# A change to a kernel

A Trainium2 kernel in raw Bass. Each change is traced through the code before it is run; then its result is given, and at the end why.

## The inputs

The reference program's inputs, by name, type and shape:

~~~text
x: float32 [1250, 768]
src: int32 [20000]
dst: int32 [20000]
edge_type_8: int32 [20000]
edge_weight: float32 [20000]
L0_gnn_W1: float32 [768, 2048]
L0_gnn_att_src1: float32 [4, 512]
L0_gnn_att_dst1: float32 [4, 512]
L0_gnn_b1: float32 [2048]
L0_gnn_W2: float32 [2048, 768]
L0_gnn_att_src2: float32 [1, 768]
L0_gnn_att_dst2: float32 [1, 768]
L0_gnn_b2: float32 [768]
L1_gnn_W1: float32 [8, 768, 768]
L1_gnn_root1: float32 [768, 768]
L1_gnn_b1: float32 [768]
L1_gnn_W2: float32 [8, 768, 768]
L1_gnn_root2: float32 [768, 768]
L1_gnn_b2: float32 [768]
L2_gnn_Wd: float32 [768, 24]
L2_gnn_bd: float32 [24]
L2_gnn_Wu: float32 [24, 768]
L2_gnn_bu: float32 [768]
L2_gnn_W1: float32 [768, 256]
L2_gnn_b1: float32 [256]
L2_gnn_W2: float32 [256, 768]
L2_gnn_b2: float32 [768]
L3_gnn_W: float32 [64, 64]
L3_gnn_attn_l: float32 [1, 12, 64]
L3_gnn_attn_r: float32 [1, 12, 64]
L3_gnn_W_res: float32 [64, 64]
~~~

## The kernel

This version passes the check below. Parts that the changes do not touch are left out, as marked.

~~~python
from contextlib import ExitStack
import concourse.bass as bass
from concourse import mybir
F32 = mybir.dt.float32
F32R = mybir.dt.float32r
BF16 = mybir.dt.bfloat16
F16 = mybir.dt.float16
I32 = mybir.dt.int32
ALU = mybir.AluOpType
ACT = mybir.ActivationFunctionType
AX_X = mybir.AxisListType.X
P = 125
NEVER = 30000.0
class Chain:
# ... lines 15 to 25 left out
        self.before = self.base + self.k
        self.base, self.k = self.before + i * per, 0
    def end(self, trips, per):
        assert self.k == per, f"{self.k} signals an iteration, not {per}"
        self.base, self.k = self.before + trips * per, 0
def build(nc, a, out):
    N, D = a["x"].shape
    E, = a["src"].shape
    NT = N // P
    KD = D // 128
    HD = D // 2
# ... lines 37 to 44 left out
    assert TAIL
    U = 4
    WIN = 32
    NW = 4 * NT
    CT = 4 * WIN
    NB = NW
    FC = R + 4
    MOST = NW * -(-ET // U)
    assert ET + U - 1 <= EP
# ... lines 54 to 63 left out
    assert NPASS >= GT * (HB + OVER + NT)
    DUMMY = (NPASS + GT) * 128
    assert HIDE % 2 == 0
    assert RA * 2 * NT % 4 == 0
    H0, C0 = a["L0_gnn_att_src1"].shape
    KC0 = C0 // 128
    _, H3, C3 = a["L3_gnn_attn_l"].shape
    BOT = a["L2_gnn_Wd"].shape[1]
    G2 = a["L2_gnn_W1"].shape[1]
    KG2 = G2 // 128
# ... lines 74 to 82 left out
    with ExitStack() as ctx:
        def sb(name, shape, dt=F32):
            return ctx.enter_context(nc.sbuf_tensor(name, shape, dt))
        def sem(name):
            return ctx.enter_context(nc.semaphore(name))
        def dram(name, shape, dt=F32):
            return nc.dram_tensor(name, shape, dt).ap()
        bank = [ctx.enter_context(nc.psum_tensor(f"bank{i}", [128, 512], F32)) for i in range(8)]
# ... lines 91 to 106 left out
        assert (NPASS + GT) * 4 <= 9 * EP
        order = edges[:, 0:(NPASS + GT) * 4].rearrange("p (t f) -> p t f", f=4)
        IDX_AT, DST_AT, W_AT = range(3)
        order_idx = order.bitcast(I32)
        idx_slot = sb("idx_slot", [128, GT], I32)
        w_slot = sb("w_slot", [128, GT])
        place_slot = sb("place_slot", [128, GT], I32)
        row_slot = sb("row_slot", [128, GT, 4])
        inv_count = sb("inv_count", [WIN, NW, R])
        dinv_win = sb("dinv_win", [WIN, NW])
        dinv = sb("dinv", [P, NT])
        stats = sb("stats", [P, NT, 2, 6])
        moments = sb("moments", [P, NT, 2])
        rstd = sb("rstd", [P, NT])
        node = N // P * D
        fixed = 2 * node + KD * N
        REST = 26300
        XW = -(-KD * N // 16) * 16
        def placed(name, at, *shape, dt=F32R):
            n = 1
            for k in shape:
                n *= k
            assert at % 16 == 0
            with nc.sbuf_tensor(name + "_before", [128, at], F32), nc.sbuf_tensor(name, [128, n], dt) as t:
                v = t[:, :]
            names = "abcd"[:len(shape)]
            return v.rearrange(f"p ({' '.join(names)}) -> p {' '.join(names)}", **dict(zip(names, shape)))
        xT_hi = placed("xT_hi", 2 * node, KD, N)
        xT_lo = placed("xT_lo", 2 * node + XW, KD, N)
        w_at = 2 * (node + XW)
        HW = KD * HD
        w_hi = placed("w_hi", w_at, 2, KD, HD)
        w_lo = placed("w_lo", w_at + 2 * HW, 2, KD, HD)
        w_raw = placed("w_raw", w_at + 4 * HW, 2, KD, HD, dt=F32)
        HR = GT // 2
        pick = placed("pick", GT * D, GT, P + 3)[:, :, 0:P]
        row_lo = placed("row_lo", GT * D + GT * 128, HR, D)
        assert GT * D + GT * 128 + HR * D <= node
        lo_more = placed("lo_more", w_at + 6 * HW, HR, D)
        row_hi = placed("row_hi", w_at + 6 * HW + HR * D, HR, D)
        hi_more = placed("hi_more", w_at + 5 * HW, HR, D)
# ... lines 148 to 153 stand in the diff
            for k in shape:
                n *= k
            if dt in (BF16, F16):
                n //= 2
            v = arena[0:parts, at:at + n]
            if dt != F32:
                v = v.bitcast(dt)
            names = "abcd"[:len(shape)]
            if len(shape) > 1:
                v = v.rearrange(f"p ({' '.join(names)}) -> p {' '.join(names)}", **dict(zip(names, shape)))
            return v
        node_a = cut(0, NT, D, parts=P)
        node_b = cut(node, NT, D, parts=P)
        xT = cut(2 * node, KD, N)
        rest = fixed
        mask = cut(rest, NT, N, parts=P)
        at = rest + NT * N
        raw = cut(at, 4, 2, 128, dt=I32)
        rows = cut(at + 1024, 4, 2, 128)
        dst_low = cut(at + 2048, 2, 128)
        diags = cut(at + 2304, 4, 128)
        iota_half = cut(at + 2816, N, dt=F16)
        at += 2816 + N
        span = cut(at, 4)
        touch = cut(at + 4, 4, ET, parts=NB)
        reach = cut(at + 4 + 4 * ET, 8, parts=NB)
        tri = cut(at + 12 + 4 * ET, NW, parts=NB)
        starts = cut(at + 12 + 4 * ET + NW, NW + 4, parts=1)
        bounds = cut(at + 16 + 4 * ET + 2 * NW, 2, NB, parts=1)
        assert at + 16 + 4 * ET + 2 * NW + 2 * NB <= rest + NT * N + 4 * N
        above = cut(0, BINS + 1, EP, dt=BF16)
        at = (BINS + 1) * EP // 2 + 1
        rank = cut(at, BINS, EP)
        at += BINS * EP
        hot_bin = cut(at, BINS, EP, dt=BF16)
        at += BINS * EP // 2
        earlier = cut(at, EP, dt=BF16)
        later = cut(at + EP // 2, EP, dt=BF16, parts=EP - 128)
# ... lines 192 to 208 left out
        assert at <= node, at
        FILL = -(-(NPASS + GT + 1) // 4)
        filling = cut((BINS + 1) * EP // 2 + 1 + BINS * EP, FILL, 4)
        assert FILL * 4 <= BINS * EP // 2
        COLS = 4 * FILL
        assert 128 * COLS * COLS < 2 ** 24
        feat = cut(node, EP, FC, dt=BF16)
        hot_src = cut(node + EP * FC // 2, U, N, dt=BF16)
        ct = cut(node + EP * FC // 2 + U * N // 2, 2, NT, CT, parts=P)
        assert EP * FC // 2 + U * N // 2 + 2 * NT * CT <= NT * C0 + 2 * C0
        at = rest + NT * N
# ... lines 220 to 223 left out
        wt = cut(at + 4 * N + KD * C0, 2, NT, CT, parts=P)
        combos = cut(at + 4 * N + KD * C0 + 2 * NT * CT, U, 4, WIN, dt=BF16)
        assert 2 * NT * CT + U * 2 * WIN <= KC0 * D
        hT = cut(at + 4 * N + 2 * KD * C0, 2, KC0, P)
        at += 4 * N + 2 * KD * C0 + 2 * KC0 * P
        s_row = cut(at, N, parts=P)
        ln_row = cut(at, N, parts=P)
        own_far = cut(at - 4 * P, 2, P, parts=P)
        own_ln = cut(at - 2 * P, 2, P, parts=P)
        s_diag = cut(at + N, 2, P + 3, parts=P)[:, :, 0:P]
        assert at + N + 256 <= rest + REST, at + N + 256 - rest
        h_head = cut(node, NT, C0, parts=P)
        hidden = cut(node + NT * C0, 2, C0, parts=P)
        att_rows = cut(node + NT * C0 + 2 * C0, 2, C0, parts=P)
        b1_row = cut(node + NT * C0 + 4 * C0, C0, parts=P)
        wide_rows = cut(rest + NT * N + 4 * N, 2, D, parts=P)
        b2_row = cut(rest + NT * N + 4 * N + 2 * D, D, parts=P)
        x_slot = cut(rest + NT * N + 4 * N + 3 * D, 2, D, parts=P)
        logit_out = cut(2 * node, 2, D, parts=P)
        res3 = cut(rest + NT * N, NT, D, parts=P)
        score3 = cut(2 * node, 4, N, parts=P)
        turned3 = cut(2 * node + 4 * N, 2, NT, P, parts=P)
        assert 6 * N <= KD * N
        al3 = cut(rest + NT * N + node, 2, NT, H3, parts=P)
        att3 = cut(rest + NT * N + node + 2 * NT * H3, 2, D, parts=P)
        w3 = cut(rest + NT * N + node + 2 * NT * H3 + 2 * D, 2, 128)
        w3T = cut(rest + NT * N + node + 2 * NT * H3 + 2 * D + 256, 2, 128)
        scratch3 = cut(rest + NT * N + node + 2 * NT * H3 + 2 * D + 512, D, parts=P)
        s_row3 = cut(rest + NT * N + node + 2 * NT * H3, 2, N, parts=P)
        s_low3 = cut(rest + NT * N + node + 2 * NT * H3 + 2 * N, 2, N, parts=P)
        s_diag3 = cut(rest + NT * N + node + 2 * NT * H3 + 4 * N, 4, P + 3, parts=P)[:, :, 0:P]
        s_row_low = iota_row[0:P, 0:N]
        low = sb("low", [P, 4])
        den = sb("den", [P, 4])
        rden = sb("rden", [P, 4])
        al_s = sb("al_s", [P, NT])
        al_d = sb("al_d", [P, NT])
        gathered = cut(0, GT, D)
        bias_row = cut(0, D, parts=P)
        y_stage = cut(w_at + 6 * HW, 4, HD, parts=P)
        wd = cut(rest, KD, BOT)
        wu = cut(rest + 256, D, parts=BOT)
        bd_col = cut(rest + 256 + D, 1, parts=BOT)
        bu_row = cut(rest + 260 + D, D, parts=P)
# ... lines 268 to 274 stand in the diff
        gb2_row = cut(rest + KG2 * D + KG2 * N, D, parts=P)
        wadj = cut(w_at, NT, NT, CT, parts=P)
# ... lines 277 to 286 stand in the diff
        y_late = dram("y_late", [(R - RA) * N, D])
        order_d = dram("order_d", [128 * COLS, 4])
        x_d = dram("x_d", [N, D])
        wadj_d = dram("wadj_d", [NT, P, NT * CT])
        dinv_d = dram("dinv_d", [N, 1])
        consts = sem("consts")
        phase_end, gate = sem("phase_end"), sem("gate")
        loaded = sem("loaded")
        dve_step = sem("dve_step")
        rows_ready, diag_ready, spans_spread = sem("rows_ready"), sem("diag_ready"), sem("spans_spread")
        reach_ready, table_made, table_ready = sem("reach_ready"), sem("table_made"), sem("table_ready")
        edges_turned, edges_taken = sem("edges_turned"), sem("edges_taken")
        hot_ready = [sem(f"hot_ready{i}") for i in range(U)]
        hot_used = [sem(f"hot_used{i}") for i in range(U)]
        window_counted, count_taken, weight_taken = sem("window_counted"), sem("count_taken"), sem("weight_taken")
        tile_turned, tile_taken = sem("tile_turned"), sem("tile_taken")
        wadj_stored, wadj_loaded = [sem(f"wadj_stored{i}") for i in range(2)], sem("wadj_loaded")
        inv_ready, inv_stored = sem("inv_ready"), sem("inv_stored")
        dinv_ready, dinv_stored, dinv_loaded = sem("dinv_ready"), sem("dinv_stored"), sem("dinv_loaded")
        pool_step, w_landed = sem("pool_step"), sem("w_landed")
        piece_made, piece_taken = sem("piece_made"), sem("piece_taken")
        score_masked, weight_made = sem("score_masked"), sem("weight_made")
        score_turned, turned_taken = sem("score_turned"), sem("turned_taken")
        agg_made, agg_taken = sem("agg_made"), sem("agg_taken")
        elu_in, elu_exp, hidden_ready = sem("elu_in"), sem("elu_exp"), sem("hidden_ready")
        hidden_turned, hT_ready, part_made, part_taken = sem("hidden_turned"), sem("hT_ready"), sem("part_made"), sem("part_taken")
        h_made, h_ready = sem("h_made"), sem("h_ready")
        diag_made, s_spread, s_row_ready = sem("diag_made"), sem("s_spread"), sem("s_row_ready")
        w3_cleared, w3_loaded, w3_turned, w3T_ready = sem("w3_cleared"), sem("w3_loaded"), sem("w3_turned"), sem("w3T_ready")
        iota_ready, bias_loaded = sem("iota_ready"), sem("bias_loaded")
        far_marked, ln_taken, own_shifted, own_ready = sem("far_marked"), sem("ln_taken"), sem("own_shifted"), sem("own_ready")
        acc_cleared, ln_shifted, own_counted, ln_out = sem("acc_cleared"), sem("ln_shifted"), sem("own_counted"), sem("ln_out")
        mask_stored, mask_loaded = [sem(f"mask_stored{i}") for i in range(2)], sem("mask_loaded")
        f_made, f_taken, r_taken = sem("f_made"), sem("f_taken"), sem("r_taken")
        t_made, t_taken = sem("t_made"), sem("t_taken")
        w_in_loaded, w_out_loaded = sem("w_in_loaded"), sem("w_out_loaded")
        att_loaded, b1_loaded = sem("att_loaded"), sem("b1_loaded")
        x_loaded = [sem(f"x_loaded{i}") for i in range(2)]
        x_used = sem("x_used")
        bulk_loaded = sem("bulk_loaded")
        raw_loaded = [sem(f"raw_loaded{i}") for i in range(2)]
        w_ready, prod_made, prod_taken = sem("w_ready"), sem("prod_made"), sem("prod_taken")
        piece_high = sem("piece_high")
        y_stored = [sem(f"y_stored{i}") for i in range(4)]
        row_landed = [sem(f"row_landed{i}") for i in range(GT)]
        idx_ready, high_ready, tile_ready, slot_used = sem("idx_ready"), sem("high_ready"), sem("tile_ready"), sem("slot_used")
        root_made, row_turned, turned_high, turned_low = sem("root_made"), sem("row_turned"), sem("turned_high"), sem("turned_low")
        sum_made, sum_taken = sem("sum_made"), sem("sum_taken")
        group_taken, acc_loaded, acc_ready, x_saved = sem("group_taken"), sem("acc_loaded"), sem("acc_ready"), [sem(f"x_saved{i}") for i in range(2)]
        edge_ready, keys_ready, above_ready = sem("edge_ready"), sem("keys_ready"), sem("above_ready")
        sums_made, sums_taken, bins_ready = sem("sums_made"), sem("sums_taken"), sem("bins_ready")
        held_made, held_taken, first_ready = sem("held_made"), sem("held_taken"), sem("first_ready")
# ... lines 339 to 344 stand in the diff
        ln_done = sem("ln_done")
        def spread(v, n):
            return v.partition_broadcast(n)
        def settle(eng):
            eng.sem_inc(gate, 1)
        phases = {}
        def next_phase(eng):
            n = phases[eng] = phases.get(eng, 0) + 1
            eng.drain().then_inc(phase_end, 1)
            eng.wait_ge(phase_end, 5 * n)
        def arrive(eng):
            phases[eng] = phases.get(eng, 0) + 1
            eng.drain().then_inc(phase_end, 1)
        def unit(u):
            return u + 1 + PRE
        def piece(u, c):
            return 3 * u + c + 1 + 3 * PRE
        counts = {}
        def tick(name, by=1):
            counts[name] = counts.get(name, 0) + by
            return counts[name]
        TURNS = [(0, 4), (4, KD - 4)]
        def pe_turn(pe, name, src, kd):
            for k in range(kd):
                for c, (t0, nt) in enumerate(PARTS):
                    q = tick(name) - 1
                    if q >= 6:
                        pe.wait_ge(piece_taken, q - 5)
                    for t in range(nt):
                        ins = pe.transpose(bank[q % 6][:, t * P:(t + 1) * P], src[:, t0 + t, k * 128:(k + 1) * 128], ident[0:P, 0:P])
                    ins.then_inc(piece_made, 1)
        def act_turn(act, name, dst, kd, done=None):
            for k in range(kd):
                for c, (t0, nt) in enumerate(PARTS):
                    q = tick(name) - 1
                    act.wait_ge(piece_made, q + 1)
                    act.copy(dst[:, k, t0 * P:(t0 + nt) * P], bank[q % 6][:, 0:nt * P]).then_inc(done or piece_taken, 1)
        def dve_turn_low(dve, c):
            for q in range(3 * KD):
                k, (t0, nt) = q // 3, PARTS[q % 3]
                v = slice(t0 * P, (t0 + nt) * P)
                dve.wait_ge(piece_high, 3 * KD * c + q + 1)
                b = (3 * KD * (c + 1) + q) % 6
                dve.tensor_tensor(xT_lo[:, k, v], bank[b][:, 0:nt * P], xT_hi[:, k, v].bitcast(F32), op=ALU.subtract).then_inc(piece_taken, 1)
# ... lines 389 to 391 left out
        def dve_norm(dve, chain, t, to):
# ... lines 393 to 399 left out
            for d in range(NT):
                dve.tensor_scalar(to[:, d], t[:, d], moments[:, d, 0:1], rstd[:, d:d + 1], op0=ALU.subtract, op1=ALU.mult).then_inc(ln_done, 1)
# ... lines 402 to 404 left out
        def act_units(act, uh, sc, tsc, elu):
            for s in range(0, NT + 3):
# ... lines 407 to 410 left out
                if elu and 0 <= s - 3:
# ... lines 412 to 417 left out
                    act.copy(hT[:, d % 2].rearrange("p k n -> p (k n)"), bank[5][:, 0:KC0 * P]).then_inc(hT_ready, 1)
# ... lines 419 to 438 left out
        def dve_units(dve, chain, uh, sc, srow, leave, late, part, before=None):
# ... lines 440 to 455 left out
        def dve_unit_mask(dve, chain, u, lag, d, sc, mask_row, srow, srow_low, ald, between=None):
# ... lines 457 to 465 left out
        def pe_unit_turn(pe, u, sc):
            pe.wait_ge(weight_made, unit(u))
            for c, (t0, nt) in enumerate(PARTS):
# ... lines 469 to 472 left out
        def act_unit_take(act, u, tsc):
            act.wait_ge(agg_made, unit(u - 2))
            for c, (t0, nt) in enumerate(PARTS):
                act.wait_ge(score_turned, piece(u, c))
                act.copy(tsc[:, t0:t0 + nt], bank[c][0:P, 0:nt * P].rearrange("p (t n) -> p t n", n=P)).then_inc(turned_taken, 1)
        def pe_unit_sum(pe, u, tsc, banks, feats):
            pe.wait_ge(agg_taken, unit(u - 2))
            for c, (t0, nt) in enumerate(PARTS):
# ... lines 481 to 486 left out
        def dve_unit_rden(dve, chain, u, d):
            dve.wait_ge(agg_made, unit(u))
            q = slice(d % 4, d % 4 + 1)
# ... lines 490 to 498 left out
        def act_spread(act, v, c, b0, srow, low):
            t0, nt = PARTS[c]
            act.wait_ge(s_spread, unit(v + (t0 + nt - 1)))
            w = slice(t0 * P, (t0 + nt) * P)
            act.copy(srow[:, w], bank[b0 + c][0:P, 0:nt * P])
# ... lines 504 to 515 left out
        def entries(engine, at, n, low, high, why=None):
# ... lines 517 to 576 left out
        def make_tile(dve, k, before, free, dst, w, hi, lo):
# ... lines 578 to 581 left out
            dve.scalar_tensor_tensor(lo, gathered[:, k], w, hi.bitcast(F32), op0=ALU.mult, op1=ALU.subtract).then_inc(tile_ready, 1)
# ... lines 583 to 596 left out
        def sum_dve(dve, c, take, between):
# ... lines 598 to 607 left out
            with dve.Fori(0, runs[0]) as j:
                first = nc.s_assert_within(j * 3 + (TILE_OF + HIDE), HIDE, HIDE + 3 * OVER - 3,
                                           skip_runtime_bounds_check_because="there are at most OVER such bodies")
                owner = nc.values_load_multi_w_load_instructions(
                    table[0:1, bass.ds(first, 3)], engines=[mybir.EngineType.DVE], min_val=0, max_val=NT - 1,
                    skip_runtime_bounds_check_because="a sum of NT - 1 comparisons")[1]
# ... lines 614 to 624 left out
            for d in range(NT):
# ... lines 626 to 628 left out
                if d:
                    dve.wait_ge(sum_made, c * NT + d)
                    take(d - 1)
                between(d)
            dve.wait_ge(sum_made, (c + 1) * NT)
            take(NT - 1)
        def pe_tile(pe, k, at, hi, lo, first, last):
            for i, rows in enumerate((hi, lo)):
# ... lines 637 to 648 left out
        def pe_root(pe, d):
            v = slice(d * P, (d + 1) * P)
# ... lines 651 to 654 left out
        def sum_pe(pe, c, between):
# ... lines 656 to 668 left out
            for d in range(NT):
# ... lines 670 to 675 left out
                ins.then_inc(sum_made, 1)
                if d + 2 < NT:
                    if d:
                        pe.wait_ge(sum_taken, c * NT + d)
# ... lines 680 to 683 left out
        def _(sp):
# ... lines 685 to 688 left out
            for i, v in enumerate([a["dst"], a["src"], a["edge_type_8"], a["edge_weight"]]):
# ... lines 690 to 764 left out
            sp.dma_start(wadj.rearrange("p d s c -> p d (s c)"), wadj_d.rearrange("d p c -> p d c")).then_inc(wadj_loaded, 16)
# ... lines 766 to 771 left out
            for i, w in enumerate((a["L3_gnn_W"], a["L3_gnn_W_res"])):
# ... lines 773 to 783 left out
        def _(pool):
# ... lines 785 to 829 left out
            for i, n in enumerate((128, EP - 128)):
                pool.tensor_tensor(tile_bins[0:n, i, 0:BINS], tile_sums[0:n, i, 0:BINS], tile_sums[0:n, i, 1:BINS + 1], op=ALU.subtract).then_inc(bins_ready, 1)
            pool.wait_ge(held_taken, 1)
            for i, per in enumerate((256, GT * 128)):
                v = slice(i * NT, (i + 1) * NT)
# ... lines 835 to 856 left out
            step(pool.tensor_tensor(hot_bin, above[:, 0:BINS], above[:, 1:BINS + 1], op=ALU.subtract))
# ... lines 858 to 917 left out
            place_rows(NG - 1, slice((NG - 1) * GT, NG * GT), None)
# ... lines 919 to 921 left out
            for c in range(2):
# ... lines 923 to 926 left out
                else:
                    pool.wait_ge(sum_made, NT)
                    pool.dma_start(w_raw[:, 1], W[0].rearrange("(k p) c -> p k c", p=128)[:, :, HD:D]).then_inc(raw_loaded[1], 16)
                    pool.wait_ge(sum_taken, NT)
# ... lines 931 to 954 left out
                assert m == 2 * R + 2
# ... lines 956 to 965 left out
        def _(act):
# ... lines 967 to 983 left out
            for w in range(NW + 3):
# ... lines 985 to 990 left out
                if w < NW:
# ... lines 992 to 994 left out
                    for c, (t0, nt) in enumerate(PARTS):
                        act.copy(ct[:, d % 2, t0:t0 + nt, WIN * i:WIN * (i + 1)],
                                 bank[3 * (w % 2) + c][0:P, 0:nt * CT].rearrange("p (t q c) -> p t q c", t=nt, q=4)[:, :, 0]).then_inc(count_taken, 1)
                if w >= 4 and i < 3:
                    t0, nt = PARTS[i]
                    act.wait_ge(tile_turned, 3 * (d - 1) + i + 1)
                    act.copy(mask[:, d - 1, t0 * P:(t0 + nt) * P], bank[6][0:P, 0:nt * P]).then_inc(tile_taken, 1)
                    if i == 2:
                        act_logs(d - 1)
                if w == 3:
                    act.wait_ge(sums_made, 1)
                    act.copy(tile_sums[:, 0, 0:BINS + 1], bank[6][:, 0:BINS + 1]).then_inc(sums_taken, 1)
                    act.copy(tile_sums[0:EP - 128, 1, 0:BINS + 1], bank[6][0:EP - 128, 32:33 + BINS]).then_inc(sums_taken, 1)
                if w == 7:
                    act.wait_ge(held_made, 1)
                    act.copy(held[:, 0:BINS], bank[6][:, 0:BINS]).then_inc(held_taken, 1)
# ... lines 1011 to 1018 left out
            with act.Fori(0, H0) as h:
                for n in range(NT):
# ... lines 1021 to 1023 left out
                    act.copy(h_head[:, n], bank[5 + n % 2][0:P, 0:C0]).then_inc(h_ready, 1)
# ... lines 1025 to 1028 left out
            act_s_row(act, H0, s_row)
            act_units(act, H0, score, turned_score, False)
            act_sqrt(act, "sqrt_act", rstd[:])
            next_phase(act)
            for c in range(2):
                if c == 0:
                    act_turn(act, "turn_act", xT_hi, KD, piece_high)
                def leave(r, h, n):
                    i = (h * NT + n) % 4
                    act.wait_ge(prod_made, unit(r * (2 * NT) + (c * R * 2 + h) * NT + n))
                    act.wait_ge(y_stored[i], (r * 5 + (c * 5 * R + (h * NT + n) // 4 + 1)) * 16)
                    act.copy(y_stage[:, i], bank[i][0:P, 0:HD]).then_inc(prod_taken, 1)
                with act.Fori(0, RA) as r:
                    for h in range(2):
                        for n in range(NT):
                            leave(r, h, n)
                past = bodies_before(mybir.EngineType.Activation, c)
                for q in range(LATE):
                    leave(RA + q // (2 * NT), q // NT % 2, q % NT)
                    if q >= LAG - 1:
                        for p in range(2 * (q - LAG) + HR if q >= LAG else 0, min(2 * (q - LAG) + HR + 2, 2 * HIDE)):
                            hidden_act(act, p, past)
                def turn_high(e):
                    for b, (k, nk) in enumerate(TURNS):
                        act.wait_ge(row_turned, 2 * e + b + 1)
                        act.activation(xT_hi[:, k:k + nk, e * P:(e + 1) * P], bank[4 + b][:, 0:nk * P].rearrange("p (k n) -> p k n", k=nk), ACT.Relu).then_inc(turned_high, 1)
                def between_act(d):
                    if c == 0:
                        for e in range(max(d - 2, 0), NT if d == NT - 1 else d - 1):
                            turn_high(e)
                act.wait_ge(w_ready, unit((c + 1) * (R + 1) * 2 - 1))
                sum_act(act, c, between_act)
                if c == 1:
                    act_sqrt(act, "sqrt_act", rstd[:])
            next_phase(act)
            act_turn(act, "turn_act", xT, KD)
            act.wait_ge(bulk_loaded, 16 * 7)
            for c, (t0, nt) in enumerate(PARTS):
# ... lines 1067 to 1072 stand in the diff
            next_phase(act)
            act_turn(act, "turn_act", xT, KD)
            act.wait_ge(w3_turned, 1)
            act.copy(w3T.rearrange("p a b -> p (a b)"), bank[6][:, 0:256]).then_inc(w3T_ready, 1)
            for n in range(NT):
                for g in range(3):
                    q = 3 * n + g
                    act.wait_ge(f_made, q + 1)
                    act.copy(res3[:, n, g * 256:(g + 1) * 256].rearrange("p (c f) -> p c f", c=2),
                             bank[q % 6][0:P, :].rearrange("p (c i f) -> p c i f", c=2, i=2)[:, :, 1]).then_inc(r_taken, 1)
            next_phase(act)
            for c in range(3):
                ins = act_spread(act, V3, c, 5, s_row3[:, 0], s_low3[:, 0])
            ins.then_inc(s_row_ready, 1)
            def act_3(u, k):
                if k + 2 >= 0:
                    act_unit_exp(act, u + (k + 2), k + 2, score3[:, (k + 2) % 4])
                if k + 1 >= 0:
                    act_unit_take(act, u + (k + 1), turned3[:, (k + 1) % 2])
            def act_pair(i, last):
                for k in range(PAIR):
                    u = i * PAIR + V3
                    if k + 2 < PAIR or not last:
                        act_3(u, k)
                    elif k + 1 < PAIR:
                        act_unit_take(act, u + (k + 1), turned3[:, (k + 1) % 2])
                    q, d = k // NT + 1, k % NT
                    if 3 <= d < 6 and (q == 1 or not last):
                        ins = act_spread(act, u + q * NT, d - 3, 5, s_row3[:, q % 2], s_low3[:, q % 2])
                        if d == 5:
                            ins.then_inc(s_row_ready, 1)
            for k in (-2, -1):
                act_3(V3, k)
            with act.Fori(0, H3 // 2 - 1) as i:
                act_pair(i, False)
            act_pair(H3 // 2 - 1, True)
            act_sqrt(act, "sqrt_act", rstd[:])
        @block.tensor
        def _(pe):
# ... lines 1112 to 1137 left out
            for w in range(NW + 3):
                d, i = w // 4, w % 4
                if w < NW:
# ... lines 1141 to 1147 left out
                    own = bank[7][:, w * FC:(w + 1) * FC]
# ... lines 1149 to 1151 left out
                    for b in acc:
                        pe.matmul(b[0:P, 0:CT], zeros[0:1, 0:P], zeros[0:1, 0:CT], start=True, stop=False)
                    pe.matmul(own, zeros[0:1, 0:128], zeros[0:1, 0:FC], start=True, stop=False)
                    with pe.Fori(first, end) as j:
                        tile = nc.s_assert_within(j * U + shift, 0, ET - 1)
                        for k in range(U):
                            pe.wait_ge(hot_ready[k], j + 1)
                            parts = combos[:, k].rearrange("p q c -> p (q c)")
                            for t in range(NT):
                                pe.matmul(acc[t // 4][0:P, (t % 4) * CT:(t % 4 + 1) * CT], hot_src[:, k, t * P:(t + 1) * P], parts, start=False, stop=False)
                            pe.matmul(own, parts, feat[:, bass.ds(tile + k, 1)].rearrange("p o c -> p (o c)"),
                                      start=False, stop=False).then_inc(hot_used[k], 1)
                    for b in acc:
                        pe.matmul(b[0:P, 0:CT], zeros[0:1, 0:P], zeros[0:1, 0:CT], start=False, stop=True)
                    pe.matmul(own, zeros[0:1, 0:128], zeros[0:1, 0:FC], start=False, stop=True).then_inc(window_counted, 1)
# ... lines 1167 to 1224 left out
            for c in range(2):
# ... lines 1226 to 1228 left out
                def product(n, h):
                    b, v = bank[(h * NT + n) % 4][0:P, 0:HD], slice(n * P, (n + 1) * P)
# ... lines 1231 to 1243 left out
                if c:
                    pe.wait_ge(sum_taken, NT)
# ... lines 1246 to 1257 left out
                        hidden_pe(pe, c, q - LAG, past, groups)
                pe.wait_ge(prod_taken, unit(p0 + R * 2 * NT - 1))
                pe.wait_ge(w_ready, unit(m0 + 2 * R + 1))
                def turn_row(e):
                    pe.wait_ge(sum_taken, e + 1)
                    if e:
                        pe.wait_ge(turned_low, 2 * e)
                    for b, (k0, nk) in enumerate(TURNS):
                        for k in range(nk):
                            ins = pe.transpose(bank[4 + b][:, k * P:(k + 1) * P], node_b[:, e, (k0 + k) * 128:(k0 + k + 1) * 128], ident[0:P, 0:P])
                        ins.then_inc(row_turned, 1)
                def between_pe(d):
                    if c == 0:
                        for e in range(max(d - 1, 0), NT if d == NT - 1 else d):
                            turn_row(e)
                sum_pe(pe, c, between_pe)
            next_phase(pe)
            pe_turn(pe, "turn_pe", node_b, KD)
            pe.wait_ge(piece_taken, counts["turn_pe"])
            pe.wait_ge(bulk_loaded, 16 * 7)
            for c, (t0, nt) in enumerate(PARTS):
                if c:
                    pe.wait_ge(t_taken, c)
                for k in range(KD):
                    ins = pe.matmul(bank[6][0:BOT, 0:nt * P], wd[:, k], xT[:, k, t0 * P:(t0 + nt) * P], start=(k == 0), stop=(k == KD - 1))
                ins.then_inc(t_made, 1)
            pe.wait_ge(t_taken, 3)
            for n in range(NT):
                if n >= 2:
                    pe.wait_ge(mm_taken, n - 1)
                for h in range(2):
                    ins = pe.matmul(bank[2 * (n % 2) + h][0:P, 0:HD], tT[:, n * P:(n + 1) * P], wu[:, h * HD:(h + 1) * HD], start=True, stop=True)
                ins.then_inc(mm_made, 1)
            pe.wait_ge(mm_taken, NT)
            pe_turn(pe, "turn_pe", node_a, KD)
            pe.wait_ge(piece_taken, counts["turn_pe"])
            for n in range(NT):
                if n >= 2:
                    pe.wait_ge(mm_taken, NT + n - 1)
# ... lines 1297 to 1313 stand in the diff
            pe.wait_ge(piece_taken, counts["turn_pe"])
            pe.wait_ge(bulk_loaded, 16 * 9)
            for n in range(NT):
                if n >= 2:
                    pe.wait_ge(mm_taken, 2 * NT + n - 1)
                for h in range(2):
                    for k in range(KG2):
                        ins = pe.matmul(bank[2 * (n % 2) + h][0:P, 0:HD], zT[:, k, n * P:(n + 1) * P], gw2[:, k, h * HD:(h + 1) * HD],
                                        start=(k == 0), stop=(k == KG2 - 1))
                ins.then_inc(mm_made, 1)
            next_phase(pe)
            pe_turn(pe, "turn_pe", node_b, KD)
            pe.wait_ge(w3_loaded, 16 * 6)
            for i in range(2):
                ins = pe.transpose(bank[6][:, i * 128:(i + 1) * 128], w3[:, i], ident[:])
            ins.then_inc(w3_turned, 1)
            pe.wait_ge(w3T_ready, 1)
            pe.wait_ge(piece_taken, counts["turn_pe"])
            for n in range(NT):
                for g in range(3):
                    q = 3 * n + g
                    if q >= 6:
                        pe.wait_ge(f_taken, q - 5)
                        pe.wait_ge(r_taken, q - 5)
                    for c in range(2):
                        ins = pe.matmul(bank[q % 6][0:P, c * 256:(c + 1) * 256], xT[:, 2 * g + c, n * P:(n + 1) * P],
                                        w3T.rearrange("p a b -> p (a b)"), start=True, stop=True)
                    ins.then_inc(f_made, 1)
            next_phase(pe)
            for t in range(NT):
                pe_spread(pe, V3 + t, t, 5, s_diag3[:, t % 4])
            pe_unit_turn(pe, V3, score3[:, 0])
            def pe_pair(i, last):
                for k in range(PAIR):
                    u, q, d = i * PAIR + V3, k // NT, k % NT
                    if k + 1 < PAIR or not last:
                        pe_unit_turn(pe, u + (k + 1), score3[:, (k + 1) % 4])
                    h = i * 2 + q
                    pe_unit_sum(pe, u + k, turned3[:, k % 2], [3 + k % 2], lambda t: [node_a[:, t, bass.ds(h * C3, C3)]])
# ... lines 1353 to 1361 left out
        def _(dve):
# ... lines 1363 to 1394 left out
            chain(dve.tensor_tensor(reach[:, 3:4], reach[:, 0:1], reach[:, 2:3], op=ALU.subtract))
# ... lines 1396 to 1408 left out
            for i, f in enumerate((DST, SRC, TYP, EW)):
# ... lines 1410 to 1416 left out
            chain(dve.tensor_tensor(edge[:, TMP], edge[:, EW], feat[:, :, R + 1], op=ALU.subtract))
            chain(dve.tensor_copy(feat[:, :, R + 2], edge[:, TMP]))
            chain(dve.tensor_tensor(edge[:, TMP], edge[:, TMP], feat[:, :, R + 2], op=ALU.subtract))
# ... lines 1420 to 1430 left out
            def finish_own(d):
                dve.wait_ge(mask_stored[d % 2], 16 * (d // 2 + 1))
                dve.wait_ge(ln_out, 2 * (d + 1))
                dve.tensor_tensor(mask[:, d, d * P:(d + 1) * P], own_far[:, d % 2], own_ln[:, d % 2], op=ALU.subtract).then_inc(own_ready, 1)
            def take_log(d):
                dve.wait_ge(far_marked, d + 1)
                dve.tensor_tensor(mask[:, d], mask[:, d], ln_row, op=ALU.subtract).then_inc(ln_taken, 1)
            def weight_sum(w):
# ... lines 1439 to 1442 left out
                for c, (t0, nt) in enumerate(PARTS):
                    dve.wait_ge(count_taken, 3 * w + c + 1)
                    dve.tensor_reduce(wt[:, d % 2, t0:t0 + nt, WIN * i:WIN * (i + 1)],
                                      bank[3 * (w % 2) + c][0:P, 0:nt * CT].rearrange("p (t q c) -> p t c q", t=nt, q=4)[:, :, :, 1:4],
# ... lines 1447 to 1474 left out
            own = bank[7][0:WIN, 0:NW * FC].rearrange("p (w f) -> p w f", f=FC)
            chain(dve.tensor_scalar(inv_count[:], own[:, :, 0:R], 1.0, None, op0=ALU.max))
            dve.reciprocal(inv_count[:], inv_count[:]).then_inc(inv_ready, 1)
            chain(dve.tensor_reduce(dinv_win[:], own[:, :, R + 1:FC], axis=AX_X, op=ALU.add))
# ... lines 1479 to 1490 left out
            with dve.Fori(0, H0) as h:
# ... lines 1492 to 1494 left out
                for n in range(NT):
                    dve.wait_ge(h_ready, h * NT + (n + 1))
                    for i, al in enumerate((al_s, al_d)):
# ... lines 1498 to 1537 left out
            def leave_b(u, d):
                r = dve_unit_rden(dve, chain, u, d)
                for g in range(2):
                    v = slice(g * HD, (g + 1) * HD)
# ... lines 1542 to 1552 left out
            for c in range(2):
# ... lines 1554 to 1556 left out
                def split(i, h):
                    dve.wait_ge(raw_loaded[h], (i + 1) * 16)
                    chain(dve.tensor_copy(w_hi[:, h], w_raw[:, h]))
                    dve.tensor_tensor(w_lo[:, h], w_raw[:, h], w_hi[:, h].bitcast(F32), op=ALU.subtract).then_inc(w_ready, 1)
# ... lines 1561 to 1586 left out
                for q in range(LATE):
                    j = q - LAG
                    if 0 <= j < HIDE:
                        if j % GT == 0:
                            owner = entries(mybir.EngineType.DVE, TILE_OF + j, min(GT, HIDE - j), 0, NT - 1, "a sum of NT - 1 comparisons")
# ... lines 1592 to 1595 left out
                    if q % NT == NT - 1:
                        m = 2 * (RA + 1) + q // NT
                        dve.wait_ge(prod_made, unit(p0 + RA * 2 * NT + q))
                        split(m // 2 + c * (R + 1), m % 2)
                def take(d):
                    for g in range(2):
                        v = node_b[:, d, g * HD:(g + 1) * HD]
                        ins = dve.tensor_tensor(v, v, bank[SUM_BANKS[d % 3] + g][0:P, 0:HD], op=ALU.add)
                    ins.then_inc(sum_taken, 1)
                def turn_low(e):
                    for b, (k, nk) in enumerate(TURNS):
                        v = (slice(None), slice(k, k + nk), slice(e * P, (e + 1) * P))
                        dve.wait_ge(turned_high, 2 * e + b + 1)
                        dve.scalar_tensor_tensor(xT_lo[v], bank[4 + b][:, 0:nk * P].rearrange("p (k n) -> p k n", k=nk), 0.0, xT_hi[v].bitcast(F32),
                                                 op0=ALU.max, op1=ALU.subtract).then_inc(turned_low, 1)
                def between_dve(d):
                    if c == 0 and d >= 2:
                        turn_low(d - 2)
                    if c == 1 and d >= 1:
                        dve.wait_ge(sum_taken, NT + d)
                        dve_stats(dve, chain, node_b, d - 1)
                sum_dve(dve, c, take, between_dve)
                if c == 0:
                    dve.wait_ge(root_made, NT)
                    split(R + 1, 0)
                    for e in (NT - 2, NT - 1):
                        turn_low(e)
                if c == 1:
                    dve.wait_ge(sum_taken, 2 * NT)
                    dve_stats(dve, chain, node_b, NT - 1)
                    dve_norm(dve, chain, node_b, node_b)
            next_phase(dve)
            dve.wait_ge(bulk_loaded, 16 * 7)
            for n in range(NT):
                dve.wait_ge(mm_made, n + 1)
                for g in range(2):
                    v = slice(g * HD, (g + 1) * HD)
                    chain.mark(dve.tensor_tensor(node_a[:, n, v], bank[2 * (n % 2) + g][0:P, 0:HD], bu_row[:, v], op=ALU.add))
# ... lines 1634 to 1651 stand in the diff
            for n in range(NT):
                dve.wait_ge(mm_made, 2 * NT + n + 1)
                for g in range(2):
                    v = slice(g * HD, (g + 1) * HD)
                    chain.mark(dve.tensor_tensor(node_a[:, n, v], bank[2 * (n % 2) + g][0:P, 0:HD], gb2_row[:, v], op=ALU.add))
                chain.wait()
                dve.tensor_tensor(node_b[:, n], node_b[:, n], node_a[:, n], op=ALU.add).then_inc(mm_taken, 1)
                dve.wait_ge(mm_taken, 2 * NT + n + 1)
                dve_stats(dve, chain, node_b, n)
            dve_norm(dve, chain, node_b, node_b)
            next_phase(dve)
            dve.wait_ge(w3_loaded, 16 * 6)
            for n in range(NT):
                for g in range(3):
                    q = 3 * n + g
                    dve.wait_ge(f_made, q + 1)
                    dve.wait_ge(r_taken, q + 1)
                    dve.tensor_copy(node_a[:, n, g * 256:(g + 1) * 256].rearrange("p (c f) -> p c f", c=2),
                                    bank[q % 6][0:P, :].rearrange("p (c i f) -> p c i f", c=2, i=2)[:, :, 0]).then_inc(f_taken, 1)
                dve.wait_ge(f_taken, 3 * (n + 1))
                for i in range(2):
                    chain(dve.tensor_tensor(scratch3, node_a[:, n], att3[:, i], op=ALU.mult))
                    chain(dve.tensor_reduce(al3[:, i, n], scratch3.rearrange("p (h c) -> p h c", c=C3), axis=AX_X, op=ALU.add))
            next_phase(dve)
            dve.wait_ge(mask_loaded, 16)
            chain(dve.tensor_scalar(al3[:, 1], al3[:, 1], SLOPE - 1.0, None, op0=ALU.mult))
            def diag_3(v, k, h, t):
                dve_diag(dve, v, 4, s_diag3[:, k % 4], al3[:, 0, t, bass.ds(h, 1)])
            def mask_3(v, m, h, between=None):
                d = m % NT
                if d == 0:
                    dve.wait_ge(s_row_ready, h + (H0 + 2))
                q = (m // NT) % 2
                dve_unit_mask(dve, chain, v, 4, m, score3[:, m % 4], mask[:, d], s_row3[:, q], s_low3[:, q],
                              al3[:, 1, d, bass.ds(h, 1)], between)
            def rden_3(v, k):
                dve.wait_ge(weight_made, unit(v))
                r = rden[:, k % 4:k % 4 + 1]
# ... lines 1690 to 1748 left out
~~~

## The check

Each version is built for the chip and then run in the instruction-level simulator with its race detector on. The run must end, and the outputs must be finite and agree with the reference within bounds. A version can fail by a data race, a semaphore race, a deadlock, NaN or inf, wrong values, a read of memory that it has not written, or a refusal by the build. The simulator fills memory that was never written with NaN and refuses most reads of bytes that still belong to an earlier tile. The race detector takes semaphore waits and drains, with what follows from them, as order. Queue order serves between TensorE's matmuls and transposes, except in the row-tile case below; on another engine it does not order a compute instruction's write after an earlier compute instruction's read, whatever the distance. It also counts as data races, when nothing orders them, two engines on one PSUM bank and 32-partition quadrant, reads included; two matmuls from different row tiles of one tiling mode into one bank and quadrant; and two Pool instructions in which different Q7 cores both read or both write the same 16 partitions, the cores being counted from each operand's start partition. A wait on an engine's compute instruction covers its earlier compute instructions. Most reads of SBUF or PSUM bytes last written under another tensor's name are refused, padding included.

## Change 1, to the kernel above

~~~diff
--- before.py
+++ after.py
@@ -148,6 +148,18 @@
         assert HR * D <= HW and w_at + 6 * HW + 2 * HR * D <= fixed + REST
         hi_slot = [row_hi[:, i] for i in range(HR)] + [hi_more[:, i] for i in range(HR)]
         lo_slot = [row_lo[:, i] for i in range(HR)] + [lo_more[:, i] for i in range(HR)]
+        xs_at = w_at + NT * NT * CT
+        mlp_end = fixed + 260 + 2 * D + N + KD * G2
+        gcn_at = -(-(mlp_end + G2) // 16) * 16
+        xT_at = 2 * node
+        ADJ = [(16, 5), (-(-fixed // 16) * 16, 3), (xT_at + NT * G2, 2)]
+        assert sum(n for _, n in ADJ) == NT and 16 + 5 * NT * CT <= node
+        assert ADJ[1][0] + 3 * NT * CT <= mlp_end
+        assert NT * G2 + 2 * NT * CT <= KD * N
+        adj_lo = [placed(f"adj_lo{d}", w_at + d * NT * CT, NT * CT)[0:P] for d in range(NT)]
+        own_lo = [placed("own_lo0", xs_at, NT, G2)[0:P], placed("own_lo1", gcn_at, NT, G2)[0:P]]
+        own_hi = [placed("own_hi0", xs_at + NT * G2, NT, G2)[0:P], placed("own_hi1", xT_at, NT, G2)[0:P]]
+        adj_hi = [placed(f"adj_hi{g}{i}", o + i * NT * CT, NT * CT)[0:P] for g, (o, n) in enumerate(ADJ) for i in range(n)]
         arena = sb("arena", [128, fixed + REST])
         def cut(at, *shape, dt=F32, parts=128):
             n = 1
@@ -268,7 +280,6 @@
         tT = cut(rest + 260 + 2 * D, N, parts=BOT)
         gw1 = cut(rest + 260 + 2 * D + N, KD, G2)
         gb1_row = cut(rest + 260 + 2 * D + N + KD * G2, G2, parts=P)
-        gcn_at = rest + 260 + 2 * D + N + KD * G2 + G2
         assert gcn_at <= w_at
         gw2 = cut(rest, KG2, D)
         zT = cut(rest + KG2 * D, KG2, N)
@@ -277,10 +288,9 @@
         agg1 = cut(gcn_at, NT, G2, parts=P)
         assert gcn_at + NT * G2 <= w_at
         assert NT * NT * CT <= 6 * HW
-        at = w_at + 6 * HW
-        xs = cut(at, NT, G2, parts=P)
-        assert at + NT * G2 <= rest + REST, at + NT * G2 - rest
-        agg2 = cut(2 * node, NT, G2, parts=P)
+        xs = cut(xs_at, NT, G2, parts=P)
+        assert xs_at + 2 * NT * G2 <= rest + REST
+        agg2 = wadj.rearrange("p d t c -> p d (t c)")[:, :, 0:G2]
         mask_d = dram("mask_d", [N, N])
         inv_d = dram("inv_d", [N * R, 1])
         y_early = dram("y_early", [RA * N, D])
@@ -339,6 +349,7 @@
         rank_made, rank_taken = sem("rank_made"), sem("rank_taken")
         order_filled, order_placed, order_loaded = sem("order_filled"), sem("order_placed"), sem("order_loaded")
         pool_done = sem("pool_done")
+        adj_high, adj_low, own_high, own_low = sem("adj_high"), sem("adj_low"), sem("own_high"), sem("own_low")
         mm_made, mm_taken = sem("mm_made"), sem("mm_taken")
         sqrt_in, sqrt_done = sem("sqrt_in"), sem("sqrt_done")
         stored = [sem(f"stored{i}") for i in range(2)]
@@ -1067,6 +1078,17 @@
                 act.wait_ge(t_made, c + 1)
                 act.activation(tT[:, t0 * P:(t0 + nt) * P], bank[6][0:BOT, 0:nt * P], ACT.Relu, bias=bd_col).then_inc(t_taken, 1)
             act_turn(act, "turn_act", xT, KD)
+            act.wait_ge(wadj_loaded, 16)
+            for d in range(ADJ[0][1]):
+                act.copy(adj_hi[d], wadj[:, d].rearrange("p t c -> p (t c)")).then_inc(adj_high, 1)
+            for n in range(NT):
+                act.wait_ge(mm_taken, NT + n + 1)
+                act.copy(own_hi[0][:, n], xs[:, n]).then_inc(own_high, 1)
+            for d in range(ADJ[0][1], NT):
+                act.copy(adj_hi[d], wadj[:, d].rearrange("p t c -> p (t c)")).then_inc(adj_high, 1)
+            for d in range(NT):
+                act.wait_ge(sum_taken, 2 * NT + d + 1)
+                act.copy(own_hi[1][:, d], agg1[:, d]).then_inc(own_high, 1)
             next_phase(act)
             act_turn(act, "turn_act", zT, KG2)
             act_sqrt(act, "sqrt_act", rstd[:])
@@ -1297,17 +1319,19 @@
                 for k in range(KD):
                     ins = pe.matmul(bank[6 + n % 2][0:P, 0:G2], xT[:, k, n * P:(n + 1) * P], gw1[:, k], start=(k == 0), stop=(k == KD - 1))
                 ins.then_inc(mm_made, 1)
-            pe.wait_ge(wadj_loaded, 16)
-            pe.wait_ge(mm_taken, 2 * NT)
-            for c, own in enumerate((xs, agg1)):
-                if c:
-                    pe.wait_ge(sum_taken, 3 * NT)
+            for c in range(2):
                 for d in range(NT):
                     q = c * NT + d
                     if q >= 4:
                         pe.wait_ge(sum_taken, 2 * NT + q - 3)
+                    if c == 0:
+                        pe.wait_ge(adj_low, d + 1)
                     for t in range(NT):
-                        ins = pe.matmul(bank[q % 4][0:P, 0:G2], wadj[:, d, t, 0:P], own[:, t], start=(t == 0), stop=(t == NT - 1))
+                        if d == 0:
+                            pe.wait_ge(own_low, c * NT + t + 1)
+                        v = slice(t * CT, t * CT + P)
+                        for i, (w, own) in enumerate(((adj_hi[d], own_hi[c]), (adj_lo[d], own_hi[c]), (adj_hi[d], own_lo[c]))):
+                            ins = pe.matmul(bank[q % 4][0:P, 0:G2], w[:, v], own[:, t], start=(t == 0 and i == 0), stop=(t == NT - 1 and i == 2))
                     ins.then_inc(sum_made, 1)
             next_phase(pe)
             pe_turn(pe, "turn_pe", agg2, KG2)
@@ -1634,18 +1658,35 @@
                 chain.wait()
                 dve.tensor_tensor(node_a[:, n], node_a[:, n], node_b[:, n], op=ALU.add).then_inc(mm_taken, 1)
             dve.wait_ge(dinv_loaded, 16)
+            def adjacency_low(d):
+                dve.wait_ge(adj_high, d + 1)
+                dve.tensor_tensor(adj_lo[d], wadj[:, d].rearrange("p t c -> p (t c)"), adj_hi[d].bitcast(F32), op=ALU.subtract).then_inc(adj_low, 1)
+            def row_low_part(c, n, own):
+                dve.wait_ge(own_high, c * NT + n + 1)
+                dve.tensor_tensor(own_lo[c][:, n], own[:, n], own_hi[c][:, n].bitcast(F32), op=ALU.subtract).then_inc(own_low, 1)
             for n in range(NT):
                 dve.wait_ge(mm_made, NT + n + 1)
                 dve.tensor_scalar(xs[:, n], bank[6 + n % 2][0:P, 0:G2], dinv[:, n:n + 1], None, op0=ALU.mult).then_inc(mm_taken, 1)
+                if n < ADJ[0][1]:
+                    adjacency_low(n)
+                if n:
+                    row_low_part(0, n - 1, xs)
+            row_low_part(0, NT - 1, xs)
+            for d in range(ADJ[0][1], NT):
+                adjacency_low(d)
+            def with_own(v, c, d):
+                dve.wait_ge(sum_made, (2 + c) * NT + d + 1)
+                chain(dve.tensor_tensor(v, bank[(c * NT + d) % 4][0:P, 0:G2], own_hi[c][:, d].bitcast(F32), op=ALU.add))
+                chain(dve.tensor_tensor(v, v, own_lo[c][:, d].bitcast(F32), op=ALU.add))
             for d in range(NT):
-                dve.wait_ge(sum_made, 2 * NT + d + 1)
-                chain(dve.tensor_tensor(agg1[:, d], bank[d % 4][0:P, 0:G2], xs[:, d], op=ALU.add))
+                with_own(agg1[:, d], 0, d)
                 chain(dve.scalar_tensor_tensor(agg1[:, d], agg1[:, d], dinv[:, d:d + 1], gb1_row, op0=ALU.mult, op1=ALU.add))
                 dve.tensor_scalar(agg1[:, d], agg1[:, d], 0.0, dinv[:, d:d + 1], op0=ALU.max, op1=ALU.mult).then_inc(sum_taken, 1)
-            dve.wait_ge(sum_taken, 3 * NT)
+                if d:
+                    row_low_part(1, d - 1, agg1)
+            row_low_part(1, NT - 1, agg1)
             for d in range(NT):
-                dve.wait_ge(sum_made, 3 * NT + d + 1)
-                chain(dve.tensor_tensor(agg2[:, d], bank[(NT + d) % 4][0:P, 0:G2], agg1[:, d], op=ALU.add))
+                with_own(agg2[:, d], 1, d)
                 dve.tensor_scalar(agg2[:, d], agg2[:, d], dinv[:, d:d + 1], None, op0=ALU.mult).then_inc(sum_taken, 1)
             next_phase(dve)
             dve.wait_ge(bulk_loaded, 16 * 9)
~~~

### Trace

1. Hunks in order.
- Placement: `xs_at`, `mlp_end`, `gcn_at`, `ADJ`, and float32r aliases `adj_lo`, `own_lo`, `own_hi`, `adj_hi` of the arena's bytes.
- `gcn_at` is aligned to 16. `xs` moves, and `agg2` moves from `2 * node` into `wadj`.
- Four new semaphores: `adj_high`, `adj_low`, `own_high`, `own_low`.
- ACT: new copies into `adj_hi`, `own_hi[0]`, `own_hi[1]` after the second `act_turn`.
- PE: each fp32 product becomes three float32r products on banks 0 to 3, with different waits.
- DVE: low parts by subtraction, and sums through `with_own`.

2. Sizes. `ADJ` counts 5+3+2, so NT = 10 and N = 1250. `TURNS`, with res3's three groups of 256, gives D = 768 and KD = 6. Then node = 7680, fixed = 22860, XW = 7504, w_at = 30368, HW = 2304, and the arena is 49160 words. With G2 = 128, `mlp_end` would be 26674, below ADJ[1]'s end 26704. With 384, `gcn_at + NT * G2` passes `w_at`. So the asserts hold for G2 = 256, the only whole number of 128s that fits: mlp_end = 27442, gcn_at = 27712 and agg1 ends at 30272, xs_at = 43168, and 43168 + 5120 = 48288 <= 49160. Also 16 + 6400 <= 7680, and 2560 + 2560 <= 7500. Every start (16, 22864, 15360, 17920, 27712, 30368, 43168, 45728) is a multiple of 16. SBUF does not grow.

3. Does `placed` accept one dimension? The call gives `rearrange("p (a) -> p a", a=1280)`, a regular one-member group. `cut` skips that case with `if len(shape) > 1`, but this alone shows no refusal. It stays a small build risk. Names such as `adj_hi00` and `own_lo1` are unique, and the code uses only `fixed`, `G2` and `CT`, already defined.

4. Do the new buffers destroy live bytes?
- adj_hi 0..4 take words 16..6416 of `node_a`. ACT writes them after `act_turn(act, "turn_act", xT, KD)`, whose last wait on `piece_made` covers all PE transposes of node_a. The next user writes `node_a[:, n, v]` in full from the bank before reading. Closed.
- adj_hi 5..7 take 22864..26704, over wd, wu, bd_col, bu_row, tT and part of gw1 (25906..27442). ACT comes there after `mm_taken, NT + n + 1` with n = 9, so 20, and DVE raises that after PE's last gw1 product. `bd_col` was read by ACT itself; `t_taken`, PE, `mm_made`, DVE and `mm_taken` put that read behind a wait. gb1_row at 27442..27698 is untouched. Closed for printed accesses.
- adj_hi 8..9 at 17920..20480 and own_hi[1] at 15360..17920 lie in xT. xT's last PE read is covered by the same 20. Closed.
- own_hi[0] at 45728..48288 and xs at 43168 lie over buffers of earlier phases, ended by `next_phase`.

5. Could an unseen load hit these? The SP lines that load gw2 (22860..24396) and gb2_row (26896..27664) are left out. gb2_row lies over gb1_row, which DVE reads for every agg1 tile, so that load had to follow aggregation already. gw2's own moment is not printed, and no fault is claimed on it. w3, for H3 = 12 near 44816, lay inside the old xs too.

6. In-place subtraction of the adjacency. `adj_lo[d]` starts at w_at + 1280d, exactly `wadj[:, d]`. ACT waits `wadj_loaded, 16`, copies, and raises `adj_high`. DVE waits d + 1, reads the arena and writes the alias at the same addresses. For d = 5, ACT reads wadj[:, 5] while only adj_lo 0..4 have been written, so no read meets another name. With fp32 `tensor_tensor` there is no 2-port mode, as the Trainium skill's page on VectorE states, so the split-half hazard of overlapping operands is absent. Closed.

7. In-place rows. For n = 0 DVE writes xs[:, 0] and `mm_taken` becomes 11; ACT copies to own_hi[0][:, 0], `own_high` 1. At n = 1 `row_low_part(0, 0, xs)` waits 1, then writes own_lo[0][:, 0] over xs[:, 0]. The wait through ACT also orders DVE's read after its own write. The last, n = 9, waits own_high 10. For c = 1, n = 0 waits 11, which ACT raises after `sum_taken` 21. n = 9 waits 20. Closed.

8. Deadlock? ACT: adj_hi 0..4, ten rows, adj_hi 5..9, ten rows. DVE at n = 4 waits adj_high 5 (no dependence on rows) and own_high 4 (needs mm_taken 14, already raised). Adjacency 5 waits adj_high 6, after ACT's tenth row, which needs mm_taken 20, also raised. PE at c = 0, d = 5 waits adj_low 6, and DVE finishes all ten before `with_own`. PE's d = 4 waits sum_taken 21. At c = 1, d = 0 PE waits own_low 11 to 20; DVE's row 19 needs ACT at sum_taken 30, raised without a second-layer product. No cycle. Each semaphore named in this step is raised only by compute instructions of one engine, so none of these waits is ambiguous.

9. PE. At q = 0 bank 0 was freed by `piece_taken`. At q = 10, bank 2, the wait is sum_taken 27, meaning q = 6 was taken. The removed `wadj_loaded`, `mm_taken` and `sum_taken, 3 * NT` waits are replaced through adj_low and own_low. Thirty products per tile have start at t = 0, i = 0 and stop at t = 9, i = 2. Each bank holds one open group, and 256 columns fit. Operands are float32r with K = 125 and M = 125, both from partition 0; stationary and moving have the same dtype. hi is rounded by an ACT write, lo by a DVE write with float32r output.

10. `with_own(v, 0, d)` reads own_lo[0], written by DVE. Its order comes from sum_made 21: PE's d = 0 products waited on all ten own_low. For c = 1 sum_made 31 does the same. Each addition and the first scaling are chained. Values: hi·hi + lo·hi + hi·lo leaves only lo·lo out, while hi + lo restores the own row. This shows no large error.

11. agg2[:, d] is the first 256 words of adj_lo[d]. Could PE still read them? The last reader is c = 1, d, and DVE waits sum_made 30 + d + 1 first. Tiles d + 1 on are at other words. PE's `pe_turn(pe, "turn_pe", agg2, KG2)` reads only words DVE wrote last under the arena's name. mask, res3, al3, zT and xT are later rewritten under that name before their printed reads. Closed.

12. The risk ranks as: unseen SP load timing over adj_hi 5..6, then the one-dimension rearrange. Neither is shown to fail. The riskiest printed access is agg2 over adj_lo, closed by `dve.wait_ge(sum_made, (2 + c) * NT + d + 1)`. The forecast is that the version passes.

Verdict before the run: it passes the check (chance of passing: 81 in 100).

### Result

The version passed the check. It also gave the right result on a Trainium2 chip.

## Why change 1 passed

A near version failed with a data race:

~~~text
RaceCondition: Single-core race (core 0)
READ(arena) without proper synchronization with prior op WRITE(arena) which is Pool instruction #994, but this READ is only synchronized with Pool instructions through #993.
Prior Instruction I-3199 :  PL Memset wait:S[phase_end]>=25 out=[dt.float32@arena_set+44816:[[49160, 128], [1, 256]]] mode=Const constant=0  update:S[w3_cleared]++1
Current Instruction I-24390 :  PE Matmult out=[dt.float32@bank1_set+250:[[512, 128], [1, 125]]] in=[dt.float32@ident_set:[[128, 125], [1, 125]], dt.float32@arena_set+44704:[[49160, 125], [1, 128]]] start_tensor_calc=True stop_tensor_calc=True is_transpose=True tile_size=(128, 128) tile_position=(0, 0) 
~~~

From that version to this one:

~~~diff
--- before.py
+++ after.py
@@ -291,5 +291,5 @@
         xs = cut(xs_at, NT, G2, parts=P)
         assert xs_at + 2 * NT * G2 <= rest + REST
-        agg2 = cut(xs_at, NT, G2, parts=P)
+        agg2 = wadj.rearrange("p d t c -> p d (t c)")[:, :, 0:G2]
         mask_d = dram("mask_d", [N, N])
         inv_d = dram("inv_d", [N * R, 1])
~~~

The easiest place to break is where agg2 lives, because agg2 outlives its phase: DVE writes it, then `pe_turn(pe, "turn_pe", agg2, KG2)` reads it after `next_phase(pe)`. In the near version `agg2 = cut(xs_at, NT, G2, parts=P)` occupied words 43168 to 45728. The `w3` buffer starts at 44816 and holds 256 words, so it lay inside. The message names the pair: a Pool Memset of 44816 to 45072, released by `phase_end` >= 25, and a PE transpose reading 44704 to 44832. That read is agg2[:, 6], columns 0 to 127 (43168 + 6 * 256 = 44704), so 16 words overlap. Both likely follow the same barrier, and nothing orders them after it.

In this version `agg2 = wadj.rearrange("p d t c -> p d (t c)")[:, :, 0:G2]` puts its last word below 30368 + 9 * 1280 + 256 = 42144, clear of w3. `xs` still covers w3, but its last printed use, own_lo[0] in `with_own`, is before the barrier.

Within the phase, agg2[:, d] overwrites adj_lo[d] only after `dve.wait_ge(sum_made, (2 + c) * NT + d + 1)`, so PE's last reads are done. The deciding rule is the message's: a read needs synchronization with the earlier write to those bytes.

The trace in hindsight. The forecast was right. Step 11 decided the within-phase half: the `sum_made` wait covers PE's last reads of adj_lo[d], recounted correctly. No step's conclusion is false, though step 3's "uses only `fixed`, `G2` and `CT`" is too short a list: the new lines also use `w_at`, `node`, `KD` and others, all defined above them too. The gap lies in steps 4, 5 and 11. Step 5 found w3 "near 44816" inside the old xs, yet no step compared agg2's new range with it, nor asked whether the next phase's Pool clear could meet PE's agg2 read. Step 4 spoke only of earlier-phase buffers for xs, though w3 comes later; the barrier covers that. The sizes of step 2 and the counts of steps 7 to 9 recompute. Step 5 rested on left-out SP loads and step 3 on the builder's one-member rearrange; the pass settles both for this version.

To carry over. When a change moves a buffer that is read after a phase barrier, compare its word range with every buffer that another engine may clear or load right after that barrier, not only with buffers of its own or earlier phases.
